# PSUM destination of the TensorE warm-up matmuls in an expert-sorted adapter kernel (down-projection, GELU, up-projection, residual, layer norm)

A Trainium2 kernel in raw Bass, reviewed for correctness before it was run.

## The reference

~~~python
import numpy as np
import jax
import jax.numpy as jnp
def _softmax(x, axis=-1):
    return jax.nn.softmax(x, axis=axis)
def _gelu(x):
    return jax.nn.gelu(x, approximate=True)
def _silu(x):
    return jax.nn.silu(x)
def _sigmoid(x):
    return jax.nn.sigmoid(x)
def _layernorm(x, axis=-1, eps=1e-05):
    m = jnp.mean(x, axis=axis, keepdims=True)
    v = jnp.var(x, axis=axis, keepdims=True)
    return (x - m) / jnp.sqrt(v + eps)
def _scatter_add(tgt, idx, src, axis=0):
    return tgt.at[idx].add(src)
def _segment_sum(src, seg, n):
    return jax.ops.segment_sum(src, seg, n)
kernel_name = 'mk_cond_seq_d1_seqx_r4_557c2a'
def setup_inputs(seed: int=0):
    np.random.seed(seed)
    _w = jnp.asarray
    def _rec_inputs():
        import jax
        import jax.numpy as jnp
        _rk = jax.random.key(seed)
        x = -1.528e-05 + 0.9999 * jax.random.normal(jax.random.fold_in(_rk, 1), (64, 64, 512), jnp.float32)
        _lenS = 64 - jax.random.randint(jax.random.fold_in(_rk, 7), (64,), 0, max(1, 64 // 4) + 1, jnp.int32)
        _lenS2 = 64 - jax.random.randint(jax.random.fold_in(_rk, 8), (64,), 0, max(1, 64 // 4) + 1, jnp.int32)
        itok_B_1_2 = jax.random.randint(jax.random.fold_in(_rk, 11), (64,), 1, 3, jnp.int32)
        return (x, itok_B_1_2)
    x, itok_B_1_2 = _rec_inputs()
    def _L0_cond_setup():
        import jax, jax.numpy as jnp
        import numpy as np
        B, S, H = (8, 512, 512)
        BN = 256
        E = 3
        LN_EPS = 1e-05
        key = jax.random.key(seed)
        ks = jax.random.split(key, 8)
        stream = jax.random.randint(ks[0], (B,), 0, E, dtype=jnp.int32)
        hidden_states = jax.random.normal(ks[1], (B, S, H), dtype=jnp.float32)
        W_down = jax.random.normal(ks[2], (E, H, BN), dtype=jnp.float32) * 0.02
        b_down = jnp.zeros((E, BN), dtype=jnp.float32)
        W_up = jax.random.normal(ks[3], (E, BN, H), dtype=jnp.float32) * 0.02
        b_up = jnp.zeros((E, H), dtype=jnp.float32)
        ln_w = jnp.ones((E, H), dtype=jnp.float32)
        ln_b = jnp.zeros((E, H), dtype=jnp.float32)
        return {'stream': stream, 'hidden_states': hidden_states, 'W_down': W_down, 'b_down': b_down, 'W_up': W_up, 'b_up': b_up, 'ln_w': ln_w, 'ln_b': ln_b}
    _L0_cond_all = _L0_cond_setup()
    _L0_cond_in = {k: v for k, v in _L0_cond_all.items() if k in ('W_down', 'b_down', 'W_up', 'b_up', 'ln_w', 'ln_b')}
    del _L0_cond_all
    return {'x': x, 'itok_B_1_2': itok_B_1_2, 'L0_cond_W_down': _L0_cond_in['W_down'], 'L0_cond_b_down': _L0_cond_in['b_down'], 'L0_cond_W_up': _L0_cond_in['W_up'], 'L0_cond_b_up': _L0_cond_in['b_up'], 'L0_cond_ln_w': _L0_cond_in['ln_w'], 'L0_cond_ln_b': _L0_cond_in['ln_b']}
def reference(x, itok_B_1_2, L0_cond_W_down, L0_cond_b_down, L0_cond_W_up, L0_cond_b_up, L0_cond_ln_w, L0_cond_ln_b):
    import jax
    import jax.numpy as jnp
    def _L0_cond_ref(stream, hidden_states, W_down, b_down, W_up, b_up, ln_w, ln_b):
        import jax, jax.numpy as jnp
        import numpy as np
        B, S, H = (8, 512, 512)
        BN = 256
        E = 3
        LN_EPS = 1e-05
        Wd = W_down[stream]
        bd = b_down[stream]
        Wu = W_up[stream]
        bu = b_up[stream]
        g = ln_w[stream]
        b = ln_b[stream]
        residual = hidden_states
        h = jnp.einsum('bsh,bhk->bsk', hidden_states, Wd) + bd[:, None, :]
        h = jax.nn.gelu(h, approximate=False)
        h = jnp.einsum('bsk,bkh->bsh', h, Wu) + bu[:, None, :]
        h = residual + h
        mean = jnp.mean(h, axis=-1, keepdims=True)
        var = jnp.mean(jnp.square(h - mean), axis=-1, keepdims=True)
        h = (h - mean) * jax.lax.rsqrt(var + LN_EPS)
        return h * g[:, None, :] + b[:, None, :]
    x = _L0_cond_ref(itok_B_1_2, x, L0_cond_W_down, L0_cond_b_down, L0_cond_W_up, L0_cond_b_up, L0_cond_ln_w, L0_cond_ln_b)
    return x
_drawn_inputs = setup_inputs
def setup_inputs(seed=0):
    import zlib
    import numpy as np
    out = dict(_drawn_inputs(seed))
    spreads = {'L0_cond_b_down': (0.0, 0.413),
     'L0_cond_b_up': (0.0, 0.1),
     'L0_cond_ln_w': (1.0, 0.2),
     'L0_cond_ln_b': (0.0, 0.1)}
    factors = {}
    for name, (base, spread) in spreads.items():
        noise = np.random.default_rng([zlib.crc32(name.encode()), seed]).standard_normal(out[name].shape)
        drawn = base * np.exp(spread * noise) if base else spread * noise
        out[name] = jnp.asarray(drawn.astype(out[name].dtype))
    for name, factor in factors.items():
        out[name] = (out[name] * factor).astype(out[name].dtype)
    return out
~~~

## The kernel before

This version passed the check below.

~~~python
from contextlib import ExitStack
import concourse.bass as bass
from concourse import mybir
F32 = mybir.dt.float32
F32R = mybir.dt.float32r
I32 = mybir.dt.int32
ALU = mybir.AluOpType
ACT = mybir.ActivationFunctionType
P = 128
LN_EPS = 1e-5
def adapter_program(nc, x, itok, w_down, b_down, w_up, b_up, ln_w, ln_b, out):
    B, S, H = x.shape
    E, _, BN = w_down.shape
    assert 2 * S == P and H % P == 0 and BN % P == 0 and B & (B - 1) == 0
    assert E == 3
    KH = H // P
    KB = BN // P
    TILES = (B + E - 1) // 2
    SLOTS = 2 * TILES
    RANGE = 1 << (E * B - 1).bit_length()
    assert RANGE * SLOTS < 2 ** 24
    TO_EVEN = 1.5 * 2 ** 24
    LAST = TILES - 2
    FAR = 8
    DEEP = 4
    PAR = 2
    UNROLL = FAR
    STORE_A_LAG = FAR + 8
    STORE_B_LAG = 6
    YBANKS = 4
    EARLY = 3
    WARM_UPS_BEFORE, WARM_UPS_AFTER = 11, 3
    with ExitStack() as ctx:
        def sb(name, shape, dt=F32):
            return ctx.enter_context(nc.sbuf_tensor(name, shape, dt))
        def ps(name, shape, dt=F32):
            return ctx.enter_context(nc.psum_tensor(name, shape, dt))
        def sem(name):
            return ctx.enter_context(nc.semaphore(name))
        ident = sb("ident", [P, P])
        half_neg = sb("half_neg", [P, 1])
        gelu_junk = sb("gelu_junk", [P, 1])
        before = sb("before", [B, B])
        slot_row = sb("slot_row", [B, SLOTS])
        batch_col = sb("batch_col", [B, 1])
        wd = sb("wd", [P, E, KH, BN])
        wd_hi = sb("wd_hi", [P, E * KH * BN], F32R)
        wd_lo = sb("wd_lo", [P, E * KH * BN], F32R)
        wu = sb("wu", [P, E, KB, H])
        wu_hi = sb("wu_hi", [P, E * KB * H], F32R)
        wu_lo = sb("wu_lo", [P, E * KB * H], F32R)
        bd_rows = sb("bd_rows", [P, E * BN])
        bu_rows = sb("bu_rows", [P, E * H])
        lnw_rows = sb("lnw_rows", [P, E * H])
        lnb_rows = sb("lnb_rows", [P, E * H])
        itok_all_i = sb("itok_all_i", [B, B], I32)
        itok_all = sb("itok_all", [B, B])
        itok_own = sb("itok_own", [B, 1])
        own_only = sb("own_only", [B, B])
        same_before = sb("same_before", [B, B])
        rank = sb("rank", [B, 1])
        of_expert = sb("of_expert", [B, E - 1, B])
        count = sb("count", [B, E - 1])
        even_count = sb("even_count", [B, E - 1])
        behind = sb("behind", [B, E - 1])
        slots_before = sb("slots_before", [B, E - 1])
        ahead = sb("ahead", [B, 1])
        pos = sb("pos", [B, 1])
        code = sb("code", [B, 1])
        key_col = sb("key_col", [B, 1])
        onehot = sb("onehot", [B, SLOTS])
        zero_row = sb("zero_row", [1, SLOTS])
        key_filled = sb("key_filled", [1, 1 + SLOTS], I32)
        key_f = sb("key_f", [1, 1 + SLOTS])
        slot_batch = sb("slot_batch", [1, SLOTS], I32)
        slot_batch_f = sb("slot_batch_f", [1, SLOTS])
        slot_same = sb("slot_same", [1, SLOTS])
        slot_store = sb("slot_store", [1, SLOTS], I32)
        io_table = sb("io_table", [1, 3 * (TILES + STORE_A_LAG)], I32)
        tile_expert = sb("tile_expert", [1, TILES], I32)
        x_sb = sb("x_sb", [P, FAR, H])
        xb = sb("xb", [P, DEEP, H])
        xT_hi = sb("xT_hi", [P, PAR, KH * P], F32R)
        xT_lo = sb("xT_lo", [P, PAR, KH * P], F32R)
        hb = sb("hb", [P, PAR, BN])
        g = sb("g", [P, PAR, BN])
        gT_hi = sb("gT_hi", [P, PAR, KB * P], F32R)
        gT_lo = sb("gT_lo", [P, PAR, KB * P], F32R)
        r_sum = sb("r_sum", [P, DEEP])
        r_nmean = sb("r_nmean", [P, DEEP])
        sq_junk = sb("sq_junk", [P, H])
        sq_sum = sb("sq_sum", [P, DEEP])
        var_eps = sb("var_eps", [P, DEEP])
        rstd = sb("rstd", [P, DEEP])
        scaled = sb("scaled", [P, DEEP, H])
        normed = sb("normed", [P, PAR, H])
        res = sb("res", [P, FAR, H])
        xT_ps = [ps(f"xT_ps{i}", [P, KH * P]) for i in range(PAR)]
        hg_ps = [ps(f"hg_ps{i}", [P, 2 * BN]) for i in range(PAR)]
        h_ps = [hg[:, 0:BN] for hg in hg_ps]
        gT_ps = [hg[:, BN:2 * BN] for hg in hg_ps]
        y_ps = [ps(f"y_ps{i}", [P, H]) for i in range(YBANKS)]
        key_ps = hg_ps[1]
        itok_in = sem("itok_in")
        wd_in = [sem(f"wd_in{e}") for e in range(E)]
        wu_in = [sem(f"wu_in{e}") for e in range(E)]
        bd_in = sem("bd_in")
        bu_in = sem("bu_in")
        lnw_in = sem("lnw_in")
        lnb_in = sem("lnb_in")
        const_raw = sem("const_raw")
        const_ready = sem("const_ready")
        sorting = sem("sorting")
        key_ready = sem("key_ready")
        slots_ready = sem("slots_ready")
        w_hi_ready = sem("w_hi_ready")
        wd_lo_ready = sem("wd_lo_ready")
        wu_lo_ready = sem("wu_lo_ready")
        x_in = [sem(f"x_in{i}") for i in range(FAR)]
        xT_ready = sem("xT_ready")
        xhi_ready = sem("xhi_ready")
        xlo_ready = sem("xlo_ready")
        h_ready = sem("h_ready")
        hb_ready = sem("hb_ready")
        g_ready = sem("g_ready")
        gT_ready = sem("gT_ready")
        ghi_ready = sem("ghi_ready")
        glo_ready = sem("glo_ready")
        y_ready = sem("y_ready")
        xb_ready = sem("xb_ready")
        r_ready = sem("r_ready")
        nmean_ready = sem("nmean_ready")
        sq_ready = sem("sq_ready")
        var_ready = sem("var_ready")
        rstd_ready = sem("rstd_ready")
        scaled_ready = sem("scaled_ready")
        normed_ready = sem("normed_ready")
        res_ready = sem("res_ready")
        last_ready = sem("last_ready")
        stored = [sem(f"stored{i}") for i in range(FAR)]
        def ds(start, n):
            return bass.ds(start, n)
        def expert_of(eng, t):
            return nc.values_load(tile_expert[0:1, ds(t, 1)], engines=[eng.engine], min_val=0, max_val=E - 1,
                                  skip_runtime_bounds_check_because="the sort clamps the experts")
        def landed_count(t, c):
            return 32 * (t // FAR + 1) if isinstance(t, int) else t * (32 // FAR) + 32 - (32 // FAR) * (c % FAR)
        def tiles(eng, step, first, last):
            whole = (last + 1 - first) // UNROLL
            with eng.Fori(0, whole) as k:
                for c in range(UNROLL):
                    step(k * UNROLL + (first + c), (first + c) % UNROLL)
            for t in range(first + whole * UNROLL, last + 1):
                step(t, t % UNROLL)
        def from_tile(t, n):
            return not isinstance(t, int) or t >= n
        def exists(t):
            return not isinstance(t, int) or 0 <= t < TILES
        def rows_of(vector, rows):
            flat = vector if len(vector.shape) == 1 else vector.rearrange("e n -> (e n)")
            return flat.rearrange("(a n) -> a n", a=1).broadcast_to([rows, flat.shape[0]])
        def load_w_down(eng, e):
            eng.dma_start(wd[:, e, :, :], w_down[e].rearrange("(c p) n -> p c n", p=P)).then_inc(wd_in[e], 16)
        def load_w_up(eng, e):
            eng.dma_start(wu[:, e, :, :], w_up[e].rearrange("(c p) n -> p c n", p=P)).then_inc(wu_in[e], 16)
        def w_down_low(eng, e):
            part = slice(e * KH * BN, (e + 1) * KH * BN)
            return eng.tensor_tensor(wd_lo[:, part], wd[:, e, :, :].rearrange("p c n -> p (c n)"),
                                     wd_hi[:, part].bitcast(F32), ALU.subtract)
        def w_up_low(eng, e):
            part = slice(e * KB * H, (e + 1) * KB * H)
            return eng.tensor_tensor(wu_lo[:, part], wu[:, e, :, :].rearrange("p c n -> p (c n)"),
                                     wu_hi[:, part].bitcast(F32), ALU.subtract)
        block = ctx.enter_context(nc.Block())
        @block.sync
        def _(sp):
            sp.dma_start(itok_all_i[:], rows_of(itok, B)).then_inc(itok_in, 16)
            load_w_down(sp, 1)
            load_w_up(sp, 0)
            sp.wait_ge(slots_ready, 2)
            last_regs = [sp.alloc_register(f"last{i}") for i in range(2 * EARLY - 1)]
            io_regs = [sp.alloc_register(f"io{i}") for i in range(3)]
            def entries(t, first, n):
                sp.reg_load(io_regs[:n], io_table[0:1, ds(3 * t + first, n)])
                return [sp.snap(reg, min_val=0, max_val=B - 1) for reg in io_regs[:n]]
            def load(t, c, batches):
                if from_tile(t, FAR):
                    sp.wait_ge(xT_ready, t - FAR + 1)
                    sp.wait_ge(xb_ready, t - FAR + 1)
                for half in range(2):
                    batch = x[ds(batches[half], 1), :, :].rearrange("a s h -> (a s) h")
                    sp.dma_start(x_sb[half * S:(half + 1) * S, c % FAR, :], batch).then_inc(x_in[c % FAR], 16)
            def store(t, c, batch):
                if isinstance(t, int) and t >= LAST:
                    sp.wait_ge(last_ready, t - LAST + 1)
                else:
                    sp.wait_ge(res_ready, t + 1)
                sp.dma_start(out[ds(batch, 1), :, :].rearrange("a s h -> (a s) h"), res[0:S, c % FAR, :],
                             bounds_check="skip_entire_dma").then_inc(stored[c % FAR], 16)
            load(0, 0, entries(0, 0, 2))
            load_w_up(sp, 1)
            load(1, 1, entries(1, 0, 2))
            sp.dma_start(bd_rows[:], rows_of(b_down, P)).then_inc(bd_in, 16)
            load_w_up(sp, 2)
            load(2, 2, entries(2, 0, 2))
            sp.dma_start(bu_rows[:], rows_of(b_up, P)).then_inc(bu_in, 16)
            load(3, 3, entries(3, 0, 2))
            load(4, 4, entries(4, 0, 2))
            sp.dma_start(lnw_rows[:], rows_of(ln_w, P)).then_inc(lnw_in, 16)
            load(5, 5, entries(5, 0, 2))
            load(6, 6, entries(6, 0, 2))
            sp.dma_start(lnb_rows[:], rows_of(ln_b, P)).then_inc(lnb_in, 16)
            for t in range(7, STORE_A_LAG):
                load(t, t, entries(t, 0, 2))
            sp.wait_ge(slots_ready, 3)
            def body(t, c):
                batch_a, batch_b, out_a = entries(t, 0, 3)
                load(t, c, (batch_a, batch_b))
                store(t - STORE_A_LAG, c - STORE_A_LAG, out_a)
            tiles(sp, body, STORE_A_LAG, TILES - 1)
            sp.reg_load(last_regs, slot_store[0:1, SLOTS - 2 * EARLY:SLOTS - 1])
            for t in range(TILES - STORE_A_LAG, TILES - EARLY):
                store(t, t, *entries(t + STORE_A_LAG, 2, 1))
            for i in range(EARLY):
                t = TILES - EARLY + i
                store(t, t, sp.snap(last_regs[2 * i], min_val=0, max_val=B - 1))
            for i in range(FAR):
                sp.wait_ge(stored[i], 32 * len(range(i, TILES, FAR)))
        @block.gpsimd
        def _(pool):
            pool.memset(ident[:], 0.0).then_inc(const_raw, 1)
            pool.memset(before[:], 0.0).then_inc(const_raw, 1)
            pool.memset(half_neg[:], -0.5).then_inc(const_ready, 1)
            pool.iota(slot_row[:], pattern=[[1, SLOTS]], base=0, channel_multiplier=0,
                      allow_small_or_imprecise_dtypes=True).then_inc(const_ready, 1)
            pool.iota(batch_col[:], pattern=[[0, 1]], base=0, channel_multiplier=1,
                      allow_small_or_imprecise_dtypes=True).then_inc(const_ready, 1)
            pool.wait_ge(const_raw, 2)
            pool.affine_select(out=before[:], in_=before[:], compare_op=ALU.is_ge, fill=1.0, base=0,
                               pattern=[[1, B]], channel_multiplier=-1).then_inc(const_ready, 1)
            pool.affine_select(out=ident[:], in_=ident[:], compare_op=ALU.not_equal, fill=1.0, base=0,
                               pattern=[[-1, P]], channel_multiplier=1).then_inc(const_ready, 1)
            for e in range(E - 1):
                pool.wait_ge(w_hi_ready, e + 1)
                w_down_low(pool, e).then_inc(wd_lo_ready, 1)
            pool.wait_ge(w_hi_ready, E + 2)
            w_up_low(pool, 1).then_inc(wu_lo_ready, 1)
            pool.wait_ge(slots_ready, 2)
            def add_bias(t, c):
                e = expert_of(pool, t)
                pool.wait_ge(x_in[c % FAR], landed_count(t, c))
                if from_tile(t, DEEP):
                    pool.wait_ge(r_ready, t - DEEP + 1)
                pool.tensor_tensor(xb[:, c % DEEP, :], x_sb[:, c % FAR, :], bu_rows[:, ds(e * H, H)],
                                   ALU.add).then_inc(xb_ready, 1)
            def power(t, c):
                pool.wait_ge(var_ready, t + 1)
                pool.tensor_tensor(rstd[:, c % DEEP:c % DEEP + 1], var_eps[:, c % DEEP:c % DEEP + 1], half_neg[:],
                                   ALU.pow).then_inc(rstd_ready, 1)
            def shift(t, c):
                e = expert_of(pool, t)
                pool.wait_ge(normed_ready, t + 1)
                if from_tile(t, FAR):
                    pool.wait_ge(stored[c % FAR], landed_count(t - FAR, c))
                pool.tensor_tensor(res[:, c % FAR, :], normed[:, c % PAR, :], lnb_rows[:, ds(e * H, H)],
                                   ALU.add).then_inc(res_ready, 1)
            pool.wait_ge(bu_in, 16)
            for t in range(DEEP):
                add_bias(t, t)
            pool.wait_ge(lnb_in, 16)
            def body(t, c):
                if exists(t - 1):
                    shift(t - 1, c - 1)
                power(t, c)
                add_bias(t + DEEP, c + DEEP)
            for t in range(FAR + 1):
                body(t, t)
            tiles(pool, body, FAR + 1, TILES - 1 - DEEP)
            for t in range(TILES - DEEP, TILES):
                if t - 1 < LAST:
                    shift(t - 1, t - 1)
                power(t, t)
        @block.scalar
        def _(act):
            load_w_down(act, 0)
            load_w_down(act, 2)
            act.wait_ge(const_ready, 1)
            act.activation(gelu_junk[:], half_neg[:], ACT.Gelu)
            def place(t):
                return nc.values_load(slot_store[0:1, ds(2 * t + 1, 1)], engines=[act.engine], min_val=0,
                                      max_val=B - 1,
                                      skip_runtime_bounds_check_because="the DMA skips what is beyond B - 1")
            def store(t, c, batch=None):
                if batch is None:
                    batch = place(t)
                if isinstance(t, int) and t >= LAST:
                    act.wait_ge(last_ready, t - LAST + 1)
                else:
                    act.wait_ge(res_ready, t + 1)
                act.dma_start(out[ds(batch, 1), :, :].rearrange("a s h -> (a s) h"), res[S:P, c % FAR, :],
                              bounds_check="skip_entire_dma").then_inc(stored[c % FAR], 16)
            def x_hi(t, c):
                act.wait_ge(xT_ready, t + 1)
                act.copy(xT_hi[:, c % PAR, :], xT_ps[c % PAR][:]).then_inc(xhi_ready, 1)
            def gelu(t, c):
                act.wait_ge(hb_ready, t + 1)
                act.activation(g[:, c % PAR, :], hb[:, c % PAR, :], ACT.Gelu).then_inc(g_ready, 1)
            def g_hi(t, c):
                act.wait_ge(gT_ready, t + 1)
                act.copy(gT_hi[:, c % PAR, :], gT_ps[c % PAR]).then_inc(ghi_ready, 1)
            def square(t, c):
                act.wait_ge(nmean_ready, t + 1)
                if from_tile(t, 1):
                    act.wait_ge(sq_ready, t)
                act.activation(sq_junk[:], y_ps[c % YBANKS][:], ACT.Square,
                               bias=r_nmean[:, c % DEEP:c % DEEP + 1],
                               accum_out=sq_sum[:, c % DEEP:c % DEEP + 1]).then_inc(sq_ready, 1)
            def rescale(t, c):
                act.wait_ge(scaled_ready, t + 1)
                act.wait_ge(rstd_ready, t + 1)
                if from_tile(t, PAR):
                    act.wait_ge(res_ready, t - PAR + 1)
                act.activation(normed[:, c % PAR, :], scaled[:, c % DEEP, :], ACT.Copy,
                               scale=rstd[:, c % DEEP:c % DEEP + 1]).then_inc(normed_ready, 1)
            for e in range(E):
                act.wait_ge(wd_in[e], 16)
                act.copy(wd_hi[:, e * KH * BN:(e + 1) * KH * BN],
                         wd[:, e, :, :].rearrange("p c n -> p (c n)")).then_inc(w_hi_ready, 1)
            def wu_high(e):
                act.wait_ge(wu_in[e], 16)
                act.copy(wu_hi[:, e * KB * H:(e + 1) * KB * H],
                         wu[:, e, :, :].rearrange("p c n -> p (c n)")).then_inc(w_hi_ready, 1)
            wu_high(0)
            x_hi(0, 0)
            wu_high(1)
            x_hi(1, 1)
            gelu(0, 0)
            wu_high(2)
            g_hi(0, 0)
            x_hi(2, 2)
            def body(t, c):
                if from_tile(t, 2):
                    g_hi(t - 1, c - 1)
                if from_tile(t, STORE_B_LAG):
                    store(t - STORE_B_LAG, c - STORE_B_LAG)
                if from_tile(t, 2):
                    square(t - 2, c - 2)
                gelu(t, c)
                x_hi(t + 2, c + 2)
                if from_tile(t, 3):
                    rescale(t - 3, c - 3)
            act.wait_ge(slots_ready, 3)
            last_places = [place(t) for t in range(TILES - EARLY, TILES)]
            for t in range(1, STORE_B_LAG + 2):
                body(t, t)
            tiles(act, body, STORE_B_LAG + 2, TILES - 3)
            last = TILES - 1
            g_hi(last - 2, last - 2)
            square(last - 3, last - 3)
            gelu(last - 1, last - 1)
            rescale(last - 4, last - 4)
            store(last - 7, last - 7)
            g_hi(last - 1, last - 1)
            square(last - 2, last - 2)
            gelu(last, last)
            rescale(last - 3, last - 3)
            store(last - 6, last - 6)
            g_hi(last, last)
            square(last - 1, last - 1)
            rescale(last - 2, last - 2)
            store(last - 5, last - 5)
            store(last - 4, last - 4)
            square(last, last)
            store(last - 3, last - 3)
            for t, batch in zip(range(TILES - EARLY, TILES), last_places):
                store(t, t, batch)
        @block.vector
        def _(dve):
            steps = [0]
            def link(ins):
                steps[0] += 1
                ins.then_inc(sorting, 1)
                dve.wait_ge(sorting, steps[0])
            dve.memset(key_filled[0:1, 0:1], -1)
            dve.memset(zero_row[:], 0.0)
            dve.wait_ge(const_ready, 5)
            dve.wait_ge(itok_in, 16)
            link(dve.tensor_scalar(itok_all[:], itok_all_i[:], 0.0, float(E - 1), ALU.max, ALU.min))
            link(dve.scalar_tensor_tensor(out=own_only[:], in0=itok_all[:], scalar=1.0, in1=ident[0:B, 0:B],
                                          op0=ALU.mult, op1=ALU.mult, accum_out=itok_own[:]))
            dve.scalar_tensor_tensor(out=same_before[:], in0=itok_all[:], scalar=itok_own[:], in1=before[:],
                                     op0=ALU.is_equal, op1=ALU.mult, accum_out=rank[:])
            for e in range(E - 1):
                dve.tensor_scalar(behind[:, e:e + 1], itok_own[:], float(e + 1), None, ALU.is_ge)
            for e in range(E - 1):
                last = dve.tensor_scalar(of_expert[:, e, :], itok_all[:], float(e), None, ALU.is_equal, ALU.add,
                                         accum_out=count[:, e:e + 1])
            link(last)
            link(dve.tensor_scalar(even_count[:], count[:], 0.5, TO_EVEN, ALU.add, ALU.add))
            dve.tensor_scalar(code[:], itok_own[:], float(B), batch_col[:], ALU.mult, ALU.add)
            link(dve.scalar_tensor_tensor(out=slots_before[:], in0=even_count[:], scalar=-TO_EVEN, in1=behind[:],
                                          op0=ALU.add, op1=ALU.mult, accum_out=ahead[:]))
            link(dve.tensor_tensor(pos[:], rank[:], ahead[:], ALU.add))
            dve.tensor_scalar(key_col[:], pos[:], float(RANGE), code[:], ALU.mult, ALU.add)
            dve.tensor_scalar(onehot[:], slot_row[:], pos[:], None, ALU.is_equal).then_inc(key_ready, 1)
            dve.wait_ge(key_ready, 2)
            link(dve.tensor_tensor_scan(key_filled[:, 1:1 + SLOTS], key_ps[0:1, 0:SLOTS], zero_row[:], 0.0,
                                        ALU.max, ALU.max))
            io_view = io_table[:].rearrange("p (t n) -> p t n", n=3)
            dve.tensor_scalar(io_view[:, 0:TILES, 0:2], key_filled[:, 1:1 + SLOTS].rearrange("p (t n) -> p t n", n=2),
                              B - 1, None, ALU.bitwise_and).then_inc(slots_ready, 1)
            dve.tensor_scalar(tile_expert[:], key_filled[:, 1:1 + SLOTS:2], B.bit_length() - 1, RANGE // B - 1,
                              ALU.logical_shift_right, ALU.bitwise_and).then_inc(slots_ready, 1)
            dve.tensor_copy(key_f[:], key_filled[:])
            link(dve.tensor_scalar(slot_batch[:], key_filled[:, 1:1 + SLOTS], B - 1, None, ALU.bitwise_and))
            link(dve.tensor_copy(slot_batch_f[:], slot_batch[:]))
            link(dve.tensor_tensor(slot_same[:], key_f[:, 1:1 + SLOTS], key_f[:, 0:SLOTS], ALU.is_equal))
            link(dve.scalar_tensor_tensor(out=slot_store[:], in0=slot_same[:], scalar=float(B), in1=slot_batch_f[:],
                                     op0=ALU.mult, op1=ALU.add))
            dve.tensor_copy(io_view[:, STORE_A_LAG:, 2], slot_store[:, 0:SLOTS:2]).then_inc(slots_ready, 1)
            dve.wait_ge(slots_ready, 3)
            e_last = [expert_of(dve, TILES - 1 - i) for i in range(EARLY)]
            dve.wait_ge(w_hi_ready, E)
            w_down_low(dve, E - 1).then_inc(wd_lo_ready, 1)
            def x_lo(t, c):
                dve.wait_ge(xhi_ready, t + 1)
                dve.tensor_tensor(xT_lo[:, c % PAR, :], xT_ps[c % PAR][:], xT_hi[:, c % PAR, :].bitcast(F32),
                                  ALU.subtract).then_inc(xlo_ready, 1)
            def down_bias(t, c):
                e = expert_of(dve, t)
                dve.wait_ge(h_ready, t + 1)
                dve.tensor_tensor(hb[:, c % PAR, :], h_ps[c % PAR], bd_rows[:, ds(e * BN, BN)],
                                  ALU.add).then_inc(hb_ready, 1)
            def g_lo(t, c):
                dve.wait_ge(ghi_ready, t + 1)
                dve.tensor_tensor(gT_lo[:, c % PAR, :], gT_ps[c % PAR], gT_hi[:, c % PAR, :].bitcast(F32),
                                  ALU.subtract).then_inc(glo_ready, 1)
            def residual(t, c):
                dve.wait_ge(y_ready, t + 1)
                dve.wait_ge(xb_ready, t + 1)
                dve.scalar_tensor_tensor(out=y_ps[c % YBANKS][:], in0=y_ps[c % YBANKS][:], scalar=1.0,
                                         in1=xb[:, c % DEEP, :], op0=ALU.mult, op1=ALU.add,
                                         accum_out=r_sum[:, c % DEEP:c % DEEP + 1]).then_inc(r_ready, 1)
            def minus_mean(t, c):
                dve.wait_ge(r_ready, t + 1)
                dve.tensor_scalar(r_nmean[:, c % DEEP:c % DEEP + 1], r_sum[:, c % DEEP:c % DEEP + 1], -1.0 / H, None,
                                  ALU.mult).then_inc(nmean_ready, 1)
            def variance(t, c):
                dve.wait_ge(sq_ready, t + 1)
                dve.tensor_scalar(var_eps[:, c % DEEP:c % DEEP + 1], sq_sum[:, c % DEEP:c % DEEP + 1], 1.0 / H, LN_EPS,
                                  ALU.mult, ALU.add).then_inc(var_ready, 1)
            def scale(t, c, e=None):
                if e is None:
                    e = expert_of(dve, t)
                if isinstance(t, int) and t == 0:
                    dve.wait_ge(lnw_in, 16)
                dve.wait_ge(sq_ready, t + 1)
                if from_tile(t, DEEP):
                    dve.wait_ge(normed_ready, t - DEEP + 1)
                dve.scalar_tensor_tensor(out=scaled[:, c % DEEP, :], in0=y_ps[c % YBANKS][:],
                                         scalar=r_nmean[:, c % DEEP:c % DEEP + 1], in1=lnw_rows[:, ds(e * H, H)],
                                         op0=ALU.add, op1=ALU.mult).then_inc(scaled_ready, 1)
            def shift_last(t, e):
                dve.wait_ge(scaled_ready, t + 1)
                dve.wait_ge(rstd_ready, t + 1)
                dve.wait_ge(stored[t % FAR], landed_count(t - FAR, t))
                dve.scalar_tensor_tensor(out=res[:, t % FAR, :], in0=scaled[:, t % DEEP, :],
                                         scalar=rstd[:, t % DEEP:t % DEEP + 1], in1=lnb_rows[:, ds(e * H, H)],
                                         op0=ALU.mult, op1=ALU.add).then_inc(last_ready, 1)
            def wu_low(e):
                dve.wait_ge(w_hi_ready, E + e + 1)
                w_up_low(dve, e).then_inc(wu_lo_ready, 1)
            x_lo(0, 0)
            wu_low(0)
            dve.wait_ge(bd_in, 16)
            down_bias(0, 0)
            x_lo(1, 1)
            wu_low(2)
            g_lo(0, 0)
            down_bias(1, 1)
            x_lo(2, 2)
            def body(t, c):
                if exists(t - 1):
                    residual(t - 1, c - 1)
                if exists(t - 2):
                    variance(t - 2, c - 2)
                if exists(t):
                    g_lo(t, c)
                if exists(t - 1):
                    minus_mean(t - 1, c - 1)
                if exists(t + 1):
                    down_bias(t + 1, c + 1)
                if exists(t + 2):
                    x_lo(t + 2, c + 2)
                if exists(t - 2):
                    scale(t - 2, c - 2)
            for t in range(1, 6):
                body(t, t % UNROLL)
            tiles(dve, body, 6, TILES - 3)
            body(TILES - 2, TILES - 2)
            last = TILES - 1
            residual(last - 1, last - 1)
            variance(last - 2, last - 2)
            scale(last - 2, last - 2, e_last[2])
            minus_mean(last - 1, last - 1)
            g_lo(last, last)
            variance(last - 1, last - 1)
            scale(last - 1, last - 1, e_last[1])
            residual(last, last)
            minus_mean(last, last)
            shift_last(last - 1, e_last[1])
            variance(last, last)
            scale(last, last, e_last[0])
            shift_last(last, e_last[0])
        @block.tensor
        def _(pe):
            pe.wait_ge(key_ready, 1)
            pe.matmul(key_ps[0:1, 0:SLOTS], key_col[:], onehot[:], start=True, stop=True).then_inc(key_ready, 1)
            def warm_up(times):
                for _ in range(times):
                    pe.matmul(y_ps[1][:, 0:P], ident[:], ident[:], start=True, stop=True)
            warm_up(WARM_UPS_BEFORE)
            expert_regs = [pe.alloc_register(f"expert{i}") for i in range(2)]
            def experts_from(t):
                pe.reg_load(expert_regs, tile_expert[0:1, ds(t, 2)])
                return [pe.snap(reg, min_val=0, max_val=E - 1) for reg in expert_regs]
            def transpose_x(t, c):
                pe.wait_ge(x_in[c % FAR], landed_count(t, c))
                for k in range(KH):
                    chunk = slice(k * P, (k + 1) * P)
                    mm = pe.transpose(xT_ps[c % PAR][:, chunk], x_sb[:, c % FAR, chunk], ident[:])
                mm.then_inc(xT_ready, 1)
            def down(t, c, e):
                w0 = e * (KH * BN)
                pe.wait_ge(xhi_ready, t + 1)
                h = h_ps[c % PAR]
                for x_half, w_half in ((xT_hi, wd_hi), (xT_hi, wd_lo), (xT_lo, wd_hi)):
                    if x_half is xT_lo:
                        pe.wait_ge(xlo_ready, t + 1)
                    for k in range(KH):
                        mm = pe.matmul(h, x_half[:, c % PAR, k * P:(k + 1) * P], w_half[:, ds(w0 + k * BN, BN)],
                                       start=(w_half is wd_hi and x_half is xT_hi and k == 0),
                                       stop=(x_half is xT_lo and k == KH - 1))
                mm.then_inc(h_ready, 1)
            def transpose_g(t, c):
                pe.wait_ge(g_ready, t + 1)
                for k in range(KB):
                    mm = pe.transpose(gT_ps[c % PAR][:, k * P:(k + 1) * P], g[:, c % PAR, k * P:(k + 1) * P], ident[:])
                mm.then_inc(gT_ready, 1)
            def up(t, c, e):
                w0 = e * (KB * H)
                if from_tile(t, YBANKS):
                    pe.wait_ge(scaled_ready, t - YBANKS + 1)
                pe.wait_ge(ghi_ready, t + 1)
                if isinstance(t, int) and t == 0:
                    pe.wait_ge(w_hi_ready, 2 * E)
                for n, (g_half, w_half) in enumerate(((gT_hi, wu_hi), (gT_hi, wu_lo), (gT_lo, wu_hi))):
                    if isinstance(t, int) and t == 0 and n == 1:
                        pe.wait_ge(wu_lo_ready, E)
                    if g_half is gT_lo:
                        pe.wait_ge(glo_ready, t + 1)
                    for k in range(KB):
                        mm = pe.matmul(y_ps[c % YBANKS][:], g_half[:, c % PAR, k * P:(k + 1) * P],
                                       w_half[:, ds(w0 + k * H, H)], start=(n == 0 and k == 0),
                                       stop=(n == 2 and k == KB - 1))
                mm.then_inc(y_ready, 1)
            pe.wait_ge(slots_ready, 2)
            transpose_x(0, 0)
            warm_up(WARM_UPS_AFTER)
            pe.wait_ge(wd_lo_ready, E)
            down(0, 0, expert_of(pe, 0))
            transpose_x(1, 1)
            e0, e1 = experts_from(0)
            transpose_g(0, 0)
            down(1, 1, e1)
            transpose_x(2, 2)
            up(0, 0, e0)
            transpose_x(3, 3)
            def body(t, c):
                e_up, e_down = experts_from(t)
                transpose_g(t, c)
                down(t + 1, c + 1, e_down)
                if exists(t + 3):
                    transpose_x(t + 3, c + 3)
                up(t, c, e_up)
            for t in range(1, YBANKS):
                body(t, t)
            tiles(pe, body, YBANKS, TILES - 4)
            body(TILES - 3, TILES - 3)
            body(TILES - 2, TILES - 2)
            e_up = expert_of(pe, TILES - 1)
            transpose_g(TILES - 1, TILES - 1)
            up(TILES - 1, TILES - 1, e_up)
_INS = ['x', 'itok_B_1_2', 'L0_cond_W_down', 'L0_cond_b_down', 'L0_cond_W_up', 'L0_cond_b_up', 'L0_cond_ln_w',
        'L0_cond_ln_b']
def kernel(**inputs):
    import numpy as _np
    import concourse.bacc as _bacc
    from concourse import mybir as _mybir
    from concourse.bass_utils import run_bass_kernel_spmd as _run
    nc = _bacc.Bacc("TRN2", target_bir_lowering=False, num_devices=1)
    arrays, args = {}, []
    for name in _INS:
        a = _np.ascontiguousarray(inputs[name])
        arrays[f"in_{name}_dram"] = a
        args.append(nc.dram_tensor(f"in_{name}_dram", a.shape, _mybir.dt.from_np(a.dtype), kind="ExternalInput").ap())
    shape = inputs['x'].shape
    args.append(nc.dram_tensor("out_dram", shape, _mybir.dt.float32, kind="ExternalOutput").ap())
    adapter_program(nc, *args)
    r = _run(nc, [arrays], core_ids=[0])
    return r.results[0]["out_dram"]
~~~

## The change

The kernel sorts 64 batches by expert into 33 two-batch tiles, then runs the adapter and layer norm with raw semaphores across five engines. Dummy identity matmuls keep TensorE busy while the sort finishes and the first tile arrives, so the array clock is up when real work begins. This version sends those dummy results to the unused down-projection accumulator `h_ps[1]` instead of the up-projection bank `y_ps[1]`. The first real use of `h_ps[1]` is `down(1, 1, e1)`, which opens with `start=True` and discards whatever the warm-up left there.

~~~diff
--- before.py
+++ after.py
@@ -517,9 +517,9 @@
             pe.wait_ge(key_ready, 1)
             pe.matmul(key_ps[0:1, 0:SLOTS], key_col[:], onehot[:], start=True, stop=True).then_inc(key_ready, 1)
             def warm_up(times):
                 for _ in range(times):
-                    pe.matmul(y_ps[1][:, 0:P], ident[:], ident[:], start=True, stop=True)
+                    pe.matmul(h_ps[1][:, 0:P], ident[:], ident[:], start=True, stop=True)
             warm_up(WARM_UPS_BEFORE)
             expert_regs = [pe.alloc_register(f"expert{i}") for i in range(2)]
             def experts_from(t):
                 pe.reg_load(expert_regs, tile_expert[0:1, ds(t, 2)])
~~~

## The check

The check is the build for the chip, then a run in the instruction-level simulator with its race detector on. The run must end, and the outputs must be finite and agree with the reference within bounds. The ways it can end:

A. it passes
B. a data race: two accesses to the same memory (SBUF, PSUM or DRAM) that nothing orders, a PSUM bank conflict among them
C. a semaphore race: a wait that different increments can meet, or an increment or clear that is not ordered with a wait and can change what the wait sees
D. deadlock or hang: instructions wait on each other for ever, whether the build finds the cycle, the simulator stops, or the run times out
E. NaN or inf turns up in an output or on the way
F. wrong values: finite, but they differ from the reference by more than the check allows
G. a read of memory that was never written or still holds another tile's data, or an access out of bounds
H. the build refuses the kernel: no space, an operand or instruction that the hardware rules do not allow, or a check of the builder such as low-precision accumulation
I. the chip stops the program with an error

## The review, before the run

The change moves one output, so the question is who else uses the new destination while the warm-ups run.

**Sizes.** B=64 and E=3, so TILES=33, SLOTS=66 and RANGE=256. Each `hg_ps[i]` is [128, 512] fp32, exactly one 2 KiB bank. Two `xT_ps`, two `hg_ps` and four `y_ps` fill the eight banks. Allocation is unchanged.

**Aliases of the new destination.** `h_ps = [hg[:, 0:BN] for hg in hg_ps]` makes `h_ps[1]` columns 0–255 of `hg_ps[1]`. `gT_ps[1]` is columns 256–511 of that bank. `key_ps = hg_ps[1]` is the same tensor again. The sort result is `key_ps[0:1, 0:SLOTS]`, partition 0, columns 0–65. The warm-ups write `h_ps[1][:, 0:P]`, all 128 partitions, columns 0–127. That range contains the whole sort result.

**First warm-up batch, the place deserving least trust.**
- PE runs `pe.wait_ge(key_ready, 1)`, then the key matmul with `.then_inc(key_ready, 1)`, then `warm_up(WARM_UPS_BEFORE)`, which is 11 matmuls with no wait before them.
- DVE runs `dve.wait_ge(key_ready, 2)`, then `tensor_tensor_scan(..., key_ps[0:1, 0:SLOTS], ...)`.
- The semaphore orders the scan after the key matmul. Nothing orders the warm-ups after the scan.
- PE's next wait is `pe.wait_ge(slots_ready, 2)`, and it comes after the 11 warm-ups.
- The scan and those writes are therefore unordered on the same bytes. The scan begins only when the key matmul's increment arrives, just as PE moves on to the warm-ups, so the two overlap in time.
- It is also a TensorE write against a VectorE read in one bank and quadrant, which the Trainium skill's PSUM page gives as a bank collision. Disjoint columns would not have helped.

**Consequence if the read loses.** Row 0 of ident·ident is [1, 0, 0, …]. The max-scan then gives 1 in every slot, which decodes to batch 1, expert 0 throughout. Only slot 0 gets a valid store position, and the rest are skipped. These values stay in index range, so no bounds fault should precede the race report.

**The earlier destination.** `y_ps[1]` had no reader until `residual(1, 1)` after `y_ready`. That write comes from PE itself in `up(1, …)`, later in its own order, so the old form was safe.

**Second batch (`WARM_UPS_AFTER` = 3).** It follows `pe.wait_ge(slots_ready, 2)`. Both increments come from DVE instructions after the linked scan, so the key row has been consumed. The next use of `hg_ps[1]` is `down(1, 1, e1)` on PE itself. `gT_ps[1]` is first written after that. Safe.

**Accumulation bits.** Each warm-up uses `start=True, stop=True`, and no other group is open in `hg_ps[1]` then. `down(0)` uses `hg_ps[0]`. Safe.

**Operands.** `ident` is complete before PE starts. DVE waits `const_ready` ≥ 5 before the work that raises `key_ready`, so PE inherits that order. The output [128, 128] fp32 fits one bank and the shapes are legal.

**Semaphores.** No increment or wait changed. `key_ready` still counts one from DVE and one from PE, and warm-ups carry no increment. No new hang or semaphore ambiguity.

**Rest of the pipeline.** Loads, bias adds, GELU, norm and stores are untouched and came from a passing version.

Chances: A 2%, B 92%, C 1%, D 0.5%, E 0.5%, F 3%, G 0.5%, H 0.3%, I 0.2%.

Forecast: B

## The result

The version failed with a data race.

~~~text
PsumBankConflict: PSUM bank conflict (core 0): DVE READ(hg_ps1) and the earlier PE WRITE(hg_ps1) both use PSUM bank 3, partitions 0-31, and nothing orders them: the earlier instruction is PE instruction #10 and engine DVE is only synchronized with PE instructions through #1. Two engines may not access one 2048-byte PSUM bank within the same 32-partition quadrant at the same time, reads included and whether or not their bytes overlap (here partitions 0-127 on PE and 0-0 on DVE): the bank is one single-ported RAM per partition and the hardware does not arbitrate. On trn2 the NEFF runs to completion and NRT reports TRAINIUM_NC_ERROR_TYPE_PSUM_COLLISION (NRT_EXEC_COMPLETED_WITH_ERR, code 1004), a colliding read can return corrupted data and a colliding Activation or DVE write is mostly dropped; measured for every pairing of a PE write, an Activation read or write and a DVE read or write in one block, clean across quadrants and across banks. Order the two with a semaphore wait, or put them on different banks. (neuron-cc's scheduler fences such pairs, in a pass concourse does not run; Tile serializes the accesses to each PSUM bank.)
Prior Instruction I-2980 :  PE Matmult out=[dt.float32@hg_ps1_set:[[512, 128], [1, 128]]] in=[dt.float32@ident_set:[[128, 128], [1, 128]], dt.float32@ident_set:[[128, 128], [1, 128]]] start_tensor_calc=True stop_tensor_calc=True tile_size=(128, 128) tile_position=(0, 0) 
Current Instruction I-2274 : DVE TensorScalarPtr wait:S[key_ready]>=2 out=[dt.int32@key_filled_set+1:[[67, 1], [1, 66]]] in=[dt.float32@hg_ps1_set:[[512, 1], [1, 66]], 0, dt.float32@zero_row_set:[[66, 1], [1, 66]]] op0=AluOpType.max reverse0=False op1=AluOpType.max reverse1=False apply_transpose=False is_tensor_scalar_addr=False is_scalar_tensor_tensor=True is_tensor_tensor_scan=True negate_second_output=False  update:S[sorting]++1
~~~

## The repair

A later version passed the same check. Against the failing version:

~~~diff
--- before.py
+++ after.py
@@ -420,14 +420,19 @@
             dve.tensor_copy(io_view[:, STORE_A_LAG:, 2], slot_store[:, 0:SLOTS:2]).then_inc(slots_ready, 1)
             dve.wait_ge(slots_ready, 3)
             e_last = [expert_of(dve, TILES - 1 - i) for i in range(EARLY)]
+            near_regs = [dve.alloc_register(f"near{i}") for i in range(4)]
+            def experts_near(t):
+                dve.reg_load(near_regs, tile_expert[0:1, ds(t - 2, 4)])
+                return [dve.snap(reg, min_val=0, max_val=E - 1) for reg in near_regs]
             dve.wait_ge(w_hi_ready, E)
             w_down_low(dve, E - 1).then_inc(wd_lo_ready, 1)
             def x_lo(t, c):
                 dve.wait_ge(xhi_ready, t + 1)
                 dve.tensor_tensor(xT_lo[:, c % PAR, :], xT_ps[c % PAR][:], xT_hi[:, c % PAR, :].bitcast(F32),
                                   ALU.subtract).then_inc(xlo_ready, 1)
-            def down_bias(t, c):
-                e = expert_of(dve, t)
+            def down_bias(t, c, e=None):
+                if e is None:
+                    e = expert_of(dve, t)
                 dve.wait_ge(h_ready, t + 1)
                 dve.tensor_tensor(hb[:, c % PAR, :], h_ps[c % PAR], bd_rows[:, ds(e * BN, BN)],
                                   ALU.add).then_inc(hb_ready, 1)
@@ -480,6 +485,7 @@
             down_bias(1, 1)
             x_lo(2, 2)
             def body(t, c):
+                near = experts_near(t) if from_tile(t, 2) and exists(t + 1) else [None] * 4
                 if exists(t - 1):
                     residual(t - 1, c - 1)
                 if exists(t - 2):
@@ -489,11 +495,11 @@
                 if exists(t - 1):
                     minus_mean(t - 1, c - 1)
                 if exists(t + 1):
-                    down_bias(t + 1, c + 1)
+                    down_bias(t + 1, c + 1, near[3])
                 if exists(t + 2):
                     x_lo(t + 2, c + 2)
                 if exists(t - 2):
-                    scale(t - 2, c - 2)
+                    scale(t - 2, c - 2, near[0])
             for t in range(1, 6):
                 body(t, t % UNROLL)
             tiles(dve, body, 6, TILES - 3)
@@ -518,7 +524,7 @@
             pe.matmul(key_ps[0:1, 0:SLOTS], key_col[:], onehot[:], start=True, stop=True).then_inc(key_ready, 1)
             def warm_up(times):
                 for _ in range(times):
-                    pe.matmul(h_ps[1][:, 0:P], ident[:], ident[:], start=True, stop=True)
+                    pe.matmul(y_ps[1][:, 0:P], ident[:], ident[:], start=True, stop=True)
             warm_up(WARM_UPS_BEFORE)
             expert_regs = [pe.alloc_register(f"expert{i}") for i in range(2)]
             def experts_from(t):
~~~

## Which parts matter

Each of these was run through the same check:

- only the part of the repair at lines 423 to 423 (from `dve.wait_ge(w_hi_ready, E)`) of the failing version: failed with a data race, as before
- only the part of the repair at lines 429 to 430 (from `def down_bias(t, c):`) of the failing version: failed with a data race, as before
- only the part of the repair at lines 521 to 521 (from `pe.matmul(h_ps[1][:, 0:P], ident[:], ident[:], start=True, stop=True)`) of the failing version: passed the check

## Why

**The fault.** The changed line is `pe.matmul(h_ps[1][:, 0:P], ident[:], ident[:], start=True, stop=True)`. Its destination is not idle. `hg_ps[1]` carries three names: `h_ps[1]` is columns 0–255, `gT_ps[1]` is columns 256–511, and `key_ps = hg_ps[1]` is the whole tensor. The tensor is [128, 512] fp32, one 2 KiB bank, which the tool calls bank 3.

When the first warm-up batch runs, that bank holds the sort result. The order of events is as follows.

1. DVE builds `onehot` and raises `key_ready` to 1.
2. PE passes `pe.wait_ge(key_ready, 1)`, runs the key matmul into `key_ps[0:1, 0:SLOTS]` and raises `key_ready` to 2.
3. PE goes straight on to `warm_up(WARM_UPS_BEFORE)`. These are 11 matmuls over partitions 0–127, columns 0–127, with no wait in front and no increment behind.
4. DVE passes `dve.wait_ge(key_ready, 2)` and starts the scan over `key_ps[0:1, 0:SLOTS]`, which is partition 0, columns 0–65.

The value 2 tells DVE only that the key matmul is done. Nothing tells PE that the scan is done, because its next wait, `pe.wait_ge(slots_ready, 2)`, stands after the 11 matmuls.

The message says the same: DVE is "only synchronized with PE instructions through #1", while the earlier write is "PE instruction #10". The printed operands are `ident` times `ident` into `hg_ps1`, and a scan reading `[[512, 1], [1, 66]]` of `hg_ps1`. Only a warm-up has the first form and only the key scan has the second.

The bytes overlap too: columns 0–65 of partition 0 lie inside the warm-up output. So this is a true overwrite hazard as well as a bank conflict.

**The repair.** One line removes the fault: the destination goes back to `y_ps[1]`. Run alone, the part at line 521 passed the check.

It cures the fault by using a bank that nobody else needs yet. The eight PSUM tensors are one bank each, so `y_ps[1]` is not the bank of `hg_ps[1]`. Its first DVE reader is `residual(1, 1)`, behind `dve.wait_ge(y_ready, t + 1)` with t = 1. Its next writer is `up(1, …)`, on PE itself, later in program order and opening with `start=True`. No access is hidden from the detector.

The rest of the repair concerns how DVE obtains expert indices: `near_regs`, `experts_near`, and the optional `e` passed to `down_bias` and `scale`. The parts at line 423 and at lines 429–430, each run alone, still failed with the data race. The edits inside `body` were not run alone. They are not needed, since the line 521 part passed without them, and they touch neither `key_ps` nor the warm-ups.

**Not settled.** The failing run printed only this report, and no run shows what the scan would have read or what the final output would have been. Keeping `h_ps[1]` and making PE wait on `slots_ready` before the first batch should also order the two. That was not run, and it would remove the work the warm-ups do during the sort.

## On a chip

It can do harm on a chip: by the Trainium skill's page "PSUM — Partial Sum Buffer", a TensorE write overlapping a VectorE read in one bank and quadrant raises `PSUM_COLLISION` (status 1004), and colliding reads mostly return wrong data. Even without a collision in time, the code lets the warm-ups overwrite the key row before the scan reads it, and that would scramble the sort. How often the two would meet on hardware is not shown.

## The review in hindsight

The review was right about the letter and the cause. The deciding step was listing every name of the new destination, ending at "`key_ps = hg_ps[1]` is the same tensor again", and then asking what holds the warm-ups back: "The semaphore orders the scan after the key matmul. Nothing orders the warm-ups after the scan." The tool's pair, a warm-up write and the key scan on `hg_ps1`, is the pair it named.

It also split the two warm-up batches correctly. The three after `pe.wait_ge(slots_ready, 2)` are ordered behind the scan, and the eleven before it are not. Its reason for calling the earlier destination safe agrees with the run in which that line alone was restored and passed.

One statement went further than the code supports: "so the two overlap in time". The code shows only that nothing orders them. The tool reports a missing order, with the write as the earlier access, and gives no timing. The decoded result, batch 1 and expert 0 in every slot, follows from the arithmetic for a fully overwritten row, but no run confirms it.

## What to carry to other kernels

When a change moves a scratch or dummy write to another PSUM tensor, list every name that shares that tensor's bank, including short-lived setup uses, and find who still has to read or write it. A producer's increment orders the reader after the producer; it does not hold back the producer engine's own next write to the same bank, which needs a wait in the other direction. In PSUM the unit to check is the bank and the 32-partition quadrant, so choosing other columns of the same bank does not separate two engines.
